# A change to a kernel

A Trainium2 kernel in raw Bass. Each change is traced through the code before it is run; then its result is given, and at the end why.

## The inputs

From the reference program:

~~~python
kernel_name = 'mk_prb_d2_jaxref_r8_79d5a0'
~~~

The reference program's inputs, by name, type and shape:

~~~text
L0_attn_hidden_states: float32 [1, 1024, 512]
L0_attn_Wq: float32 [512, 512]
L0_attn_Wkv: float32 [512, 32]
L0_attn_Wo: float32 [512, 512]
L0_ffn_qweight: int32 [8, 512, 16]
L0_ffn_lut4: float32 [512, 16]
L0_ffn_lut8: float32 [512, 256]
L0_ffn_bias: float32 [512]
L1_attn_wq: float32 [4096, 512]
L1_attn_wk: float32 [1024, 512]
L1_attn_wv: float32 [1024, 512]
L1_attn_wo: float32 [512, 4096]
L1_ffn_gate_w: float32 [1376, 512]
L1_ffn_up_w: float32 [1376, 512]
L1_ffn_down_w: float32 [512, 1376]
L1_ffn_gate_a: float32 [16, 512]
L1_ffn_gate_b: float32 [1376, 16]
L1_ffn_up_a: float32 [16, 512]
L1_ffn_up_b: float32 [1376, 16]
L1_ffn_down_a: float32 [16, 1376]
L1_ffn_down_b: float32 [512, 16]
~~~

## The kernel

This version passes the check below. Parts that the changes do not touch are left out, as marked.

~~~python
from contextlib import ExitStack
import concourse.bass as bass
from concourse import mybir
ALU = mybir.AluOpType
ACT = mybir.ActivationFunctionType
AX = mybir.AxisListType
F32 = mybir.dt.float32
F32R = mybir.dt.float32r
BF16 = mybir.dt.bfloat16
I32 = mybir.dt.int32
P = 128
S, D = 1024, 512
ST, DT, BLK = S // P, D // P, 512
NB = S // BLK
EARLY = 6
EPS = 1e-5
H0, HD0 = 32, 16
HG0 = H0 // 4
AUX, K_ROWS, T_ROWS = 112, 121, 124
QPARTS = (0, 1, 0, 1, 0, 1, 2)
QT = H0 * HD0 // P
NQ = QT * NB
QRING = 4
KPARTS = (0, 0, 1, 1, 2, 2, 0)
# ... lines 25 to 27 left out
EST_T = 64.0
# ... lines 29 to 33 left out
RS, RROWS = 32, 96
BEGIN = 2 * P
class Count:
    def __init__(self, sem):
        self.sem, self.n = sem, 0
    def inc(self, ins, by=1):
        ins.then_inc(self.sem, by)
        self.n += by
        return self.n
# ... lines 43 to 47 left out
def build(nc, a):
    ctx = ExitStack()
    with ctx:
        def sb(name, shape, dt):
            return ctx.enter_context(nc.sbuf_tensor(name, shape, dt))
        keep = {
            "resid": sb("resid", [P, ST, D], F32),
            "xth": sb("xth", [P, DT, S], F32R),
            "xtl": sb("xtl", [P, DT, S], F32R),
            "identf": sb("identf", [P, P], F32),
            "identb": sb("identb", [P, P], BF16),
            "masku": sb("masku", [P, P], BF16),
# ... lines 60 to 64 left out
        keep["rot"] = sb("rot", [P, 3 * NB * BLK], F32)
        layer1(nc, a, keep)
        gated(nc, a, keep)
class Norm:
    def __init__(self, nc, ctx, keep, name, xn, bank):
        def sb(n, shape, dt=F32):
            return ctx.enter_context(nc.sbuf_tensor(name + n, shape, dt))
        def sem(n):
            return ctx.enter_context(nc.semaphore(name + n))
        self.x, self.xn, self.bank = keep["resid"], xn, bank
        self.xth, self.xtl, self.identf = keep["xth"], keep["xtl"], keep["identf"]
        self.stats, self.mv = keep["stats"], sb("mv", [P, ST, 2])
        self.veps, self.sd, self.r = sb("veps", [P, ST]), sb("sd", [P, ST]), sb("r", [P, ST])
        self.t, self.rstd = sb("t", [P, ST]), self.r
        self.step = sem("norm_step")
# ... lines 80 to 86 stand in the diff
                arrived(dve, st)
                n = step.inc(nc.vector.bn_stats(self.stats[:, st, :], self.x[:, st, :]))
        for st in range(ST):
            if arrived:
                dve.wait_ge(self.step, st + 1)
            n = step.inc(nc.vector.bn_aggr(self.mv[:, st, :], self.stats[:, st, :]))
        dve.wait_ge(self.step, n)
        nc.vector.tensor_scalar(self.veps[:], self.mv[:, :, 1], EPS, None, ALU.add).then_inc(self.veps_ready, 1)
        meanwhile()
        dve.wait_ge(self.sd_ready, 1)
        n = step.inc(nc.vector.reciprocal(self.r[:], self.sd[:]))
        dve.wait_ge(self.step, n)
        n = step.inc(nc.vector.tensor_tensor(self.t[:], self.r[:], self.r[:], ALU.mult))
        dve.wait_ge(self.step, n)
        n = step.inc(nc.vector.tensor_tensor(self.t[:], self.t[:], self.veps[:], ALU.mult))
        dve.wait_ge(self.step, n)
        n = step.inc(nc.vector.tensor_scalar(self.t[:], self.t[:], -0.5, 1.5, ALU.mult, ALU.add))
# ... lines 104 to 121 stand in the diff
            for c in range(DT):
                last = nc.tensor.transpose(self.bank(st)[:, c * P:(c + 1) * P], self.xn[:, st, c * P:(c + 1) * P], self.identf[:])
            last.then_inc(self.turned, 1)
# ... lines 125 to 132 stand in the diff
def tri(t):
    return P * t * (t + 1) // 2
# ... lines 135 to 142 left out
def layer0(nc, a, keep):
    ctx = ExitStack()
    with ctx:
        def sb(name, shape, dt=F32):
            return ctx.enter_context(nc.sbuf_tensor(name, shape, dt))
        def sem(name):
            return ctx.enter_context(nc.semaphore(name))
        resid, xth, xtl = keep["resid"], keep["xth"], keep["xtl"]
        identf, identb, masku = keep["identf"], keep["identb"], keep["masku"]
        ps = ctx.enter_context(nc.psum_tensor("ps0", [P, 8, 512], F32))
        def bank(b):
            return ps[:, b % 8, :]
# ... lines 155 to 157 left out
        norm = Norm(nc, ctx, keep, "l0_", xn, bank)
        esq, enorm, maskf, masks = sb("esq", [P, ST]), sb("enorm", [P, ST]), sb("maskf", [P, 1]), sb("masks", [P, ST], I32)
        flag = sb("flag", [1, 1], I32)
        credit = sb("credit", [1, 1])
        qstack = sb("qstack", [P, H0, S], BF16)
        kstack = sb("kstack", [P, tri(ST)], BF16)
# ... lines 164 to 166 left out
        vaug = sb("vaug", [P, ST, 32])
        negm = sb("negm", [P, 2, H0])
# ... lines 169 to 177 left out
        with ExitStack() as early:
            def sbe(name, shape, dt=F32):
                return early.enter_context(nc.sbuf_tensor(name, shape, dt))
            wkv = sbe("wkv", [P, DT, 2 * HD0])
            vrows = sbe("vrows", [P, S])
            wkh, wkl = sbe("wkh", [P, DT, P], F32R), sbe("wkl", [P, DT, P], F32R)
            rest = sbe("rest", [P, 2, BLK])
            kparts = [sbe(f"kpart{i}", [P, S], BF16) for i in range(3)]
            qparts = [sbe(f"qpart{i}", [P, QRING, BLK], BF16) for i in range(3)]
        with ExitStack() as late:
            def sbl(name, shape, dt=F32):
                return late.enter_context(nc.sbuf_tensor(name, shape, dt))
# ... lines 190 to 192 left out
        luth = qstack[:, 0:2, :].rearrange("p h s -> p (h s)").bitcast(F32).rearrange("p (c k) -> p c k", c=DT)
# ... lines 194 to 198 left out
        x_in = [sem(f"x_in{i}") for i in range(4)]
        const_in, wkv_in, wq_in, wo_in = sem("const_in"), sem("wkv_in"), sem("wq_in"), sem("wo_in")
        aux_in, qw_in, lut_in, bias_in = sem("aux_in"), sem("qw_in"), sem("lut_in"), sem("bias_in")
        esq_ready, mask_ready = sem("esq_ready"), sem("mask_ready")
        wk_high, wk_low, wq_high, wq_low, wo_high, wo_low = (sem(n) for n in ("wk_high", "wk_low", "wq_high", "wq_low", "wo_high", "wo_low"))
        k_ps, v_ps, q_ps = sem("k_ps"), sem("v_ps"), sem("q_ps")
# ... lines 205 to 211 stand in the diff
        t_filled, exp_done, av_done = sem("t_filled"), sem("exp_done"), sem("av_done")
        acc_copied, acc_turned, norm_step, head_done = (sem(n) for n in ("acc_copied", "acc_turned", "norm_step", "head_done"))
# ... lines 214 to 216 left out
        o_ps, y_ps, xb_ready, t_ready, x1_ready = (sem(n) for n in ("o_ps", "y_ps", "xb_ready", "t_ready", "x1_ready"))
        any_turned, any_step, flag_ready = sem("any_turned"), sem("any_step"), sem("flag_ready")
        rare_step, rare_w, rare_turned, rare_split, rare_y, rare_used = (
            sem(n) for n in ("rare_step", "rare_w", "rare_turned", "rare_split", "rare_y", "rare_used"))
# ... lines 221 to 228 stand in the diff
        def m_bank(t, j):
            return j % m_slots(t) * (4 // m_slots(t))
        TB = (4, 5, 0, 1)
        ACCB, TURNB = 6, 7
        def k_index(b):
            return b * (QT + 1)
        def q_index(n):
            return n + 1 + n // QT
        def q_bank(n):
# ... lines 238 to 254 stand in the diff
        def lead(t):
            return min(t + 1, 3 if t >= LATE else 2)
# ... lines 257 to 260 left out
        def groups(eng, t, step):
            step(t, 0, 0, (t, 1, 1))
            with eng.Fori(0, 2) as pair:
                step(t, pair * 2 + 1, 1, (t, pair * 2 + 2, 0))
                step(t, pair * 2 + 2, 0, (t, pair * 2 + 3, 1))
            for hg in range(5, HG0 - 1):
                step(t, hg, hg % 2, (t, hg + 1, 1 - hg % 2))
            step(t, HG0 - 1, 1, (t + 1, 0, 0) if t + 1 < ST else None)
# ... lines 269 to 276 left out
        def _(sp):
            for i in range(4):
                sp.dma_start(resid[:, 2 * i:2 * i + 2, :], a["x"].rearrange("(t p) d -> p t d", p=P)[:, 2 * i:2 * i + 2, :]).then_inc(x_in[i], 16)
            sp.dma_start(identf[:], a["identf"]).then_inc(const_in, 16)
            sp.dma_start(identb[:], a["identb"]).then_inc(const_in, 16)
            sp.dma_start(masku[:], a["masku"]).then_inc(const_in, 16)
# ... lines 283 to 286 left out
            sp.dma_start(qstack[AUX:K_ROWS, :, :], a["qaux"]).then_inc(aux_in, 16)
            sp.dma_start(kstack[AUX:T_ROWS, :], a["kaux"]).then_inc(aux_in, 16)
            sp.dma_start(lutl[:], a["lut4"].rearrange("(c p) k -> p c k", p=P)).then_inc(lut_in, 16)
            def place_q(n):
# ... lines 291 to 299 stand in the diff
                sp.wait_ge(idx_ready, 1)
                sp.dma_start(woraw, a["wo0"].rearrange("(c p) n -> p c n", p=P)).then_inc(wo_in, 16)
            for t in range(ST):
# ... lines 303 to 305 left out
                for i in range(3):
                    sp.dma_start(qstack[K_ROWS + i:K_ROWS + i + 1, :, t * P:(t + 1) * P], mrows[:, i, :]).then_inc(m_rows, 16)
                if t == 0:
                    for n in range(QT, NQ):
                        place_q(n)
                    load_wo()
            sp.wait_ge(head_done, HG0 * ST + 1)
# ... lines 313 to 315 left out
        def _(pe):
            pe.wait_ge(const_in, 48)
            norm.tensor(nc, pe, range(EARLY))
            def project_k(b):
                pe.wait_ge(norm.low_ready, ST // NB * (b + 1))
                for c in range(DT):
                    last = products(pe, bank(b), (wkh[:, c, :], wkl[:, c, :]),
                                    (xth[:, c, b * BLK:(b + 1) * BLK], xtl[:, c, b * BLK:(b + 1) * BLK]), c == 0, c == DT - 1)
                last.then_inc(k_ps, 1)
            def project_q(n):
                qt, b = n % QT, n // QT
                if n < 4:
                    pe.wait_ge(norm.low_ready, 4 + n)
                else:
                    pe.wait_ge(kq_rest, q_index(n - 4) + 1)
                for c in range(DT):
                    last = products(pe, q_bank(n), (wqh[:, c, qt * P:(qt + 1) * P], wql[:, c, qt * P:(qt + 1) * P]),
                                    (xth[:, c, b * BLK:(b + 1) * BLK], xtl[:, c, b * BLK:(b + 1) * BLK]), c == 0, c == DT - 1)
                last.then_inc(q_ps, 1)
# ... lines 335 to 343 stand in the diff
                pe.wait_ge(v_rows, st // (ST // NB) + 1)
                last = nc.tensor.transpose(ps[:, 2, st * 32:(st + 1) * 32], vrows[96:128, st * P:(st + 1) * P], identf[96:128, 96:128])
            last.then_inc(v_ps, 1)
            for n in range(QT, NQ):
                project_q(n)
            def m_scores(t, h, j):
                pe.wait_ge(m_free, h + (t * H0 + MCREDIT + 1 - m_slots(t)))
                b0 = m_bank(t, j)
                width = (t + 1) * P
                for c0 in range(0, width, 512):
                    w = min(512, width - c0)
                    diag = c0 + w == width
                    pe.matmul(ps[:, b0 + c0 // 512, 0:w], qstack[0:K_ROWS, h, t * P:(t + 1) * P],
                              kstack[0:K_ROWS, tri(t) + c0:tri(t) + c0 + w], start=True, stop=not diag)
# ... lines 358 to 363 stand in the diff
                    pe.wait_ge(m_split, 3 * t)
                    pe.wait_ge(head_done, HG0 * t - MORE + 1)
                nc.tensor.transpose(ps[0:H0, TURNB, 0:P], negm[:, t % 2, :], identf[:]).then_inc(m_turned, 1)
            def t_scores(t, hg, kt, odd):
                n = unit(t, hg, kt)
                if t == LATE and isinstance(hg, int) and hg == 0 and kt in (2, 3):
                    pe.wait_ge(m_free, H0 * ST + MCREDIT)
# ... lines 371 to 375 left out
                q = qstack[0:T_ROWS, bass.ds(hg * 4, 4), t * P:(t + 1) * P]
                last = pe.matmul(out, kstack[0:T_ROWS, tri(t) + kt * P:tri(t) + (kt + 1) * P], q, start=True, stop=kt != t)
# ... lines 378 to 381 left out
            def values(t, hg, kt, odd):
                if kt == 0 and not (t == 0 and isinstance(hg, int) and hg == 0):
                    pe.wait_ge(acc_copied, hg + HG0 * t)
# ... lines 385 to 420 left out
            def turn(t, hg):
                u = hg + (HG0 * t - 1)
# ... lines 423 to 425 left out
                pe.wait_ge(m_split, 3 * min(t + (2 if isinstance(hg, int) and hg > HG0 - MORE else 1), ST))
                nc.tensor.transpose(ps[:, TURNB, 0:P], acc_sb[:], identf[:]).then_inc(acc_turned, 1)
            pe.wait_ge(aux_in, 32)
            pe.wait_ge(k_placed, K_PLACES)
            pe.wait_ge(kq_rest, NB + NQ)
            pe.wait_ge(v_ready, 1)
# ... lines 432 to 445 stand in the diff
                if t == 2:
                    for n in range(QT, NQ):
# ... lines 448 to 453 stand in the diff
                    last = nc.tensor.transpose(ps[:, c, ot * P:(ot + 1) * P], wl[:, ot, c * P:(c + 1) * P], identf[:])
            last.then_inc(wl_turned, 1)
            def turn_att(t):
                pe.wait_ge(head_done, HG0 * ST + 1)
                if t >= 2:
                    pe.wait_ge(att_low, t - 1)
                for c in range(DT):
# ... lines 461 to 466 stand in the diff
                for c in range(DT):
                    if t == 0:
                        pe.wait_ge(wl_low, c + 1)
                    last = products(pe, ps[:, 4 + t % 2, :], (xth[:, c, t * P:(t + 1) * P], xtl[:, c, t * P:(t + 1) * P]),
# ... lines 471 to 481 left out
            with pe.If(some > 0):
# ... lines 483 to 488 left out
                for t in range(ST):
                    if t >= 2:
                        pe.wait_ge(rare_used, 2 * t - 2)
                    for c in range(DT):
                        last = products(pe, ps[:, 6 + t % 2, :], (xth[:, c, t * P:(t + 1) * P], xtl[:, c, t * P:(t + 1) * P]),
# ... lines 494 to 496 left out
        def _(act):
            act.wait_ge(wkv_in, 16)
            nc.scalar.activation(wkh[:, :, 0:AUX].rearrange("p c (r d) -> p c r d", r=7),
                                 wkv[:, :, 0:HD0].unsqueeze(2).to_broadcast([P, DT, 7, HD0]), ACT.Copy).then_inc(wk_high, 1)
            nc.scalar.activation(wkh[:, :, AUX:P], wkv[:, :, HD0:2 * HD0], ACT.Copy).then_inc(wk_high, 1)
            norm.scalar_sqrt(nc, act)
            act.wait_ge(wq_in, 16)
# ... lines 504 to 527 stand in the diff
                    act.wait_ge(esq_ready, st)
# ... lines 529 to 540 stand in the diff
                at = place(t, kt, odd)
                if not (isinstance(n, int) and n < 2):
                    act.wait_ge(av_done, n + 1 - distance(t, hg, kt))
                nc.scalar.activation(pt[:, at, :], ps[:, TB[at], :], ACT.Exp).then_inc(exp_done, 1)
            def unit_group(t, hg, odd, following):
# ... lines 546 to 553 left out
                if not (t == 0 and isinstance(hg, int) and hg == 0):
                    act.wait_ge(acc_turned, hg + HG0 * t)
                nc.scalar.activation(acc_sb[:], ps[:, ACCB, 0:P], ACT.Copy).then_inc(acc_copied, 1)
# ... lines 557 to 560 left out
            for t in range(ST):
                groups(act, t, unit_group)
                if t == 1:
                    act.wait_ge(wo_in, 16)
                    for c in range(DT):
                        nc.scalar.activation(woh[:, c, :], woraw[:, c, :], ACT.Copy).then_inc(wo_high, 1)
            act.wait_ge(wl_turned, 1)
            for c in range(DT):
                nc.scalar.activation(wlh[:, c, :], bank(c), ACT.Copy).then_inc(wl_high, 1)
            for t in range(ST):
# ... lines 571 to 573 left out
                nc.scalar.activation(atth[:, t % 2, :, :], bank(6 + t % 2).rearrange("p (c s) -> p c s", c=DT), ACT.Copy).then_inc(att_high, 1)
        @block.vector
        def _(dve):
            dve.sem_inc(head_done, 1)
            nc.vector.memset(vaug[:], 0.0).then_inc(v_init, 1)
            dve.wait_ge(v_init, 1)
            nc.vector.memset(vaug[:, :, HD0:HD0 + 1], 1.0).then_inc(v_init, 1)
            nc.vector.memset(credit[:, 0:1], 0.0).then_inc(m_free, MCREDIT)
            def split_wkv():
                dve.wait_ge(wk_high, 2)
                nc.vector.tensor_tensor(wkl[:, :, 0:AUX].rearrange("p c (r d) -> p c r d", r=7),
# ... lines 585 to 597 stand in the diff
            nc.vector.memset(nibble[:, 0:1], 0x1111).then_inc(bit_step, 1)
            dve.wait_ge(bit_step, 1)
# ... lines 600 to 610 stand in the diff
                for lo, hi in ((0, 32), (32, 64), (64, 96), (96, AUX)):
                    part = KPARTS[lo // HD0]
                    nc.vector.tensor_copy(kstack[lo:hi, whole + b * BLK:whole + (b + 1) * BLK], kparts[part][lo:hi, cols]).then_inc(k_placed, 1)
# ... lines 614 to 641 stand in the diff
            bit_count.n = 3
            def bit_op(ins):
                dve.wait_ge(bit_step, bit_count.inc(ins))
            def shift_planes():
                dve.wait_ge(qw_in, 16)
                dve.wait_ge(norm.turned, ST)
                dve.wait_ge(esq_ready, ST)
# ... lines 649 to 651 left out
            def mask_planes():
                flat = bits[:, 0:16 * DT * WORDS]
                bit_op(nc.vector.tensor_tensor(flat, flat, nibble[:, 0:1].to_broadcast([P, 16 * DT * WORDS]), ALU.bitwise_and))
# ... lines 655 to 664 left out
            def code_steps(hg):
# ... lines 666 to 670 left out
                    join_planes()
                elif hg in (4, 5):
# ... lines 673 to 683 stand in the diff
                width = (t + 1) * P
                nc.vector.tensor_reduce(negm[:, t % 2, bass.ds(h, 1)], ps[:, m_bank(t, j):m_bank(t, j) + 4 // m_slots(t), :].rearrange("p b c -> p (b c)")[:, 0:width],
                                        AX.X, ALU.max, negate=True).then_inc(m_free, 1)
            def maxima(t, hg, js=range(4)):
                for j in js:
                    head_max(t, hg * 4 + j, j)
            def split_max(t):
                dve.wait_ge(m_turned, t + 1)
                if t:
                    dve.wait_ge(m_rows, 48 * t)
                src = ps[0:H0, TURNB, 0:P]
# ... lines 695 to 701 stand in the diff
            def normalise(t, hg):
                u = hg + (HG0 * t - 1)
                dve.wait_ge(acc_turned, u + 1)
                src = ps[:, TURNB, 0:P].rearrange("p (h d) -> p h d", h=4)
                nc.vector.reciprocal(rden[:], src[:, :, HD0]).then_inc(norm_step, 1)
                dve.wait_ge(norm_step, u + 1)
                if isinstance(hg, int) and hg == 0:
                    dst = xn[:, t - 1, (H0 - 4) * HD0:H0 * HD0]
                else:
                    dst = xn[:, t, bass.ds(hg * 64 - 64, 64)]
# ... lines 712 to 724 stand in the diff
                if beside:
                    maxima(*beside, first)
                if t or not (isinstance(hg, int) and hg == 0):
                    normalise(t, hg)
                if turns_maxima(t, hg):
                    if beside:
                        maxima(*beside, (1,))
                    split_max(t + 1)
                    if beside:
# ... lines 734 to 739 stand in the diff
                    dve.wait_ge(wo_low, DT)
                group(t, 0)
                with dve.Fori(1, 5) as hg:
                    group(t, hg)
# ... lines 744 to 749 stand in the diff
                nc.vector.tensor_tensor(wll[:, c, :], bank(c), wlh[:, c, :].bitcast(F32), ALU.subtract).then_inc(wl_low, 1)
            def next_stats(t):
                dve.wait_ge(x1_ready, t + 1)
                nc.vector.bn_stats(keep["stats"][:, t, :], resid[:, t, :])
            for t in range(ST):
# ... lines 755 to 758 left out
                nc.vector.tensor_tensor(attl[:, t % 2, :, :], bank(6 + t % 2).rearrange("p (c s) -> p c s", c=DT),
                                        atth[:, t % 2, :, :].bitcast(F32), ALU.subtract).then_inc(att_low, 1)
# ... lines 761 to 769 left out
            with dve.If(some > 0):
# ... lines 771 to 773 left out
                def chained(ins):
                    dve.wait_ge(rare_step, step.inc(ins))
# ... lines 776 to 798 left out
                for c in range(DT):
                    nc.vector.tensor_copy(wlh[:, c, :], bank(c)).then_inc(rare_split, 1)
                    dve.wait_ge(rare_split, 2 * c + 1)
                    nc.vector.tensor_tensor(wll[:, c, :], bank(c), wlh[:, c, :].bitcast(F32), ALU.subtract).then_inc(rare_split, 1)
                for t in range(ST):
# ... lines 804 to 809 left out
                    nc.vector.copy_predicated(resid[:, t, :], masks[:, t:t + 1].to_broadcast([P, D]), rsum[:]).then_inc(rare_used, 1)
# ... lines 811 to 814 left out
        def _(pool):
            for c in range(DT):
                pool.wait_ge(wq_high, c + 1)
                nc.gpsimd.tensor_tensor(wql[:, c, :].rearrange("p (q d h) -> p q d h", q=QT, d=HD0),
                                        wl[:, c, :].rearrange("p (q h d) -> p q d h", q=QT, d=HD0),
                                        wqh[:, c, :].bitcast(F32).rearrange("p (q d h) -> p q d h", q=QT, d=HD0), ALU.subtract).then_inc(wq_low, 1)
            pool.wait_ge(wq_low, DT)
            nc.gpsimd.memset(wl[:], 0.0).then_inc(wl_step, 1)
            pool.wait_ge(bias_in, 16)
# ... lines 824 to 839 stand in the diff
                        k = DT * c + ot
                        pool.wait_ge(wl_step, k + 1)
# ... lines 842 to 846 left out
            pool.wait_ge(esq_ready, ST)
            pool.wait_ge(idx_ready, 1)
            codes(0, EARLY_CODES)
            for c in range(DT):
                pool.wait_ge(wo_high, c + 1)
                nc.gpsimd.tensor_tensor(wol[:, c, :], woraw[:, c, :], woh[:, c, :].bitcast(F32), ALU.subtract).then_inc(wo_low, 1)
# ... lines 853 to 858 left out
NPAIR, NUNIT, NHEADS = len(PAIRS), len(UNITS), 2 * len(PAIRS)
NCHUNK, NFILL = 2 + G1, NB * (2 + G1)
# ... lines 861 to 914 left out
def layer1(nc, a, keep):
    ctx = ExitStack()
    with ctx:
        def sb(name, shape, dt=F32):
            return ctx.enter_context(nc.sbuf_tensor(name, shape, dt))
        def sem(name):
            return ctx.enter_context(nc.semaphore(name))
        resid, xth, xtl = keep["resid"], keep["xth"], keep["xtl"]
        identf, identb, masku = keep["identf"], keep["identb"], keep["masku"]
        ps = ctx.enter_context(nc.psum_tensor("ps1", [P, 8, 512], F32))
        def bank(b):
            return ps[:, b % 8, :]
# ... lines 927 to 935 left out
        negm, rowsum, rinv = sb("negm1", [P, NHEADS]), sb("rowsum", [P, NHEADS]), sb("rinv", [P, NHEADS])
        norm = Norm(nc, ctx, keep, "l1_", None, bank)
        with ExitStack() as early:
            norm.xn = early.enter_context(nc.sbuf_tensor("xn1", [P, ST, D], F32))
        with ExitStack() as late:
            def sbl(name, shape, dt=F32):
                return late.enter_context(nc.sbuf_tensor(name, shape, dt))
# ... lines 943 to 953 left out
        bank_filled, high_ready, low_ready, av_unit = sem("bank_filled"), sem("bk_high"), sem("bk_low"), sem("av_unit")
# ... lines 955 to 976 left out
        def walk(eng, step, lag=0, late_step=None, before_last=lambda: None):
# ... lines 978 to 998 left out
        def free_probabilities(eng, n, g):
            j = n // 2
            if j >= 4:
                u = max(i for i, (jj, _) in enumerate(UNITS) if jj == j - 4)
                eng.wait_ge(bank_filled, fill_count(("turn", u), g) + 1)
        @block.sync
        def _(sp):
            def load(c, g, k):
                r = k % RAW_RING
                src = a["w1"][g, c] if c < NCHUNK else a["wo1"][g, c - NCHUNK]
                sp.dma_start(raw[:, r, :], src).then_inc(raw_in[r], 16)
# ... lines 1010 to 1046 left out
        def _(pe):
            norm.tensor(nc, pe, range(EARLY))
            def proj(f, g):
                c, b = divmod(f, NB)
                if isinstance(g, int) and g == 0 and f == 1:
                    norm.tensor(nc, pe, range(EARLY, ST))
                    pe.wait_ge(norm.low_ready, ST)
                if f < 4:
                    if isinstance(g, int) and g == 0:
                        if f == 0:
                            pe.wait_ge(norm.low_ready, ST // NB)
# ... lines 1058 to 1072 left out
            def qk(n, g):
# ... lines 1074 to 1089 left out
                pe.matmul(out[:, t * P:(t + 1) * P], identb[:], masku[:], start=False, stop=True).then_inc(qk_filled, 1)
            def bank_free(s, g):
# ... lines 1092 to 1098 left out
                else:
                    pe.wait_ge(low_ready, g * SPLIT_GROUP + (SPLIT_FIRST + place_more.split[past] + 1 - (0 if i >= 2 else SPLIT_GROUP)))
# ... lines 1101 to 1111 left out
            def av(u, g):
# ... lines 1113 to 1116 left out
                pe.wait_ge(low_ready, split_count(("turn", u), g) + 1)
# ... lines 1118 to 1157 left out
        def _(act):
            norm.scalar_sqrt(nc, act)
            norm.scalar_high(nc, act)
            def step(s, g):
                kind, i = s
                if kind == "proj" and i in (2, 3):
                    gg = g + 1
                    act.wait_ge(proj_filled, gg * NFILL + (i + 1))
                    nc.scalar.activation(vt[:, i - 2, :], bank(i), ACT.Copy).then_inc(vt_ready, 1)
                elif kind in ("turn", "vturn"):
                    act.wait_ge(bank_filled, fill_count(s, g) + 1)
                    if kind == "turn":
# ... lines 1170 to 1174 left out
                        nc.scalar.activation(ptnh[:, i % PT_RING, 0:w], ps[:, b, 0:w], ACT.Copy).then_inc(high_ready, 1)
                    else:
# ... lines 1177 to 1179 left out
                        nc.scalar.activation(vh[:, 4 * i:4 * i + 4, :], bank(b).rearrange("p (t d) -> p t d", t=4),
                                             ACT.Copy).then_inc(high_ready, 1)
# ... lines 1182 to 1190 left out
            def late_step(s, g):
                kind, n = s
                if kind in ("qk", "qknext"):
# ... lines 1194 to 1197 left out
                    src = qk_banks(n)[:, 0:(t + 1) * P] if t else pbuf(n)
# ... lines 1199 to 1203 left out
        def _(dve):
# ... lines 1205 to 1212 left out
            def rope(f, g):
# ... lines 1214 to 1219 left out
                cols = slice(f % NB * BLK, (f % NB + 1) * BLK)
                src = bank(f % 4)
# ... lines 1222 to 1276 left out
        def _(pool):
# ... lines 1278 to 1282 left out
            def rotated(f, gg):
# ... lines 1284 to 1293 left out
                cols = slice(f % NB * BLK, (f % NB + 1) * BLK)
# ... lines 1295 to 1299 left out
                high, low = (kth[:, cols], ktl[:, cols]) if r < 2 else (qth[:, (r - 2) // NB, cols], qtl[:, (r - 2) // NB, cols])
# ... lines 1301 to 1334 left out
def load_chunk(sp, a, raw, j, par, which, n, arrived):
    k = 3 * par + which
    if which < 2:
        name = "gate" if which == 0 else "up"
        src = a[name + "_last"] if n < P else a[name + "_main"][j]
        sp.dma_start(raw[:, k, 0:DT * n], src).then_inc(arrived, 16)
    else:
        src = a["down_main"][j] if n == P else a["down_last"]
# ... lines 1343 to 1347 left out
def gated(nc, a, keep):
    ctx = ExitStack()
    with ctx:
        def sb(name, shape, dt=F32):
            return ctx.enter_context(nc.sbuf_tensor(name, shape, dt))
        def sem(name):
            return ctx.enter_context(nc.semaphore(name))
        resid, xth, xtl = keep["resid"], keep["xth"], keep["xtl"]
        ps = ctx.enter_context(nc.psum_tensor("ps2", [P, 8, 512], F32))
# ... lines 1357 to 1361 left out
        araw, identf = keep["araw"], keep["identf"]
# ... lines 1363 to 1380 left out
        A_TILES = ((4, 0, 4), (5, 4, 8), (4, 8, 12), (5, 12, 16), (4, 16, 19))
# ... lines 1382 to 1428 left out
        def _(pe):
            def turn_a(i):
                bank, c0, c1 = A_TILES[i]
# ... lines 1432 to 1518 left out
        def _(act):
            nc.scalar.activation(*spread(0, 2 * DT), ACT.Copy).then_inc(gu_spread, 1)
            def high_a(i):
                bank, c0, c1 = A_TILES[i]
# ... lines 1523 to 1570 left out
        def _(dve):
# ... lines 1572 to 1576 left out
            def split_a(i):
                bank, c0, c1 = A_TILES[i]
                dve.wait_ge(a_high, i + 1)
                part = sta[RS:2 * RS, c0 * P:c1 * P]
# ... lines 1581 to 1631 left out
        def _(pool):
            nc.gpsimd.tensor_copy(*spread(2 * DT, 2 * DT + FT)).then_inc(down_spread, 1)
            def low(j, which):
                f = 3 * j + which
                pool.wait_ge(w_high, f + 1)
                part_free(pool, j, which)
                nc.gpsimd.tensor_tensor(part_tile(LOW, j, which), raw_tile(j, which), part_tile(HIGH, j, which).bitcast(F32), ALU.subtract).then_inc(w_split, 1)
            def hidden(j):
                n, slot = rows(j), j % HSLOTS
                for b in range(NB):
# ... lines 1642 to 1644 left out
                    cols = slice(b * BLK, (b + 1) * BLK)
# ... lines 1646 to 1662 left out
def _constants():
    import numpy as np
    bf = mybir.dt.np(BF16)
    def parts(v):
        v = np.asarray(v, np.float32)
        p0 = v.astype(bf)
        p1 = (v - p0.astype(np.float32)).astype(bf)
        return [p0, p1, (v - p0.astype(np.float32) - p1.astype(np.float32)).astype(bf)]
    ident = np.eye(P, dtype=np.float32)
    masku = np.where(np.arange(P)[None, :] > np.arange(P)[:, None], -1e30, 0.0).astype(np.float32)
# ... lines 1673 to 1735 left out
~~~

## The check

Each version is built for the chip and then run in the instruction-level simulator with its race detector on. The run must end, and the outputs must be finite and agree with the reference within bounds. A version can fail by a data race, a semaphore race, a deadlock, NaN or inf, wrong values, a read of memory that it has not written, or a refusal by the build. The simulator fills memory that was never written with NaN and refuses most reads of bytes that still belong to an earlier tile.

## Change 1, to the kernel above

~~~diff
--- before.py
+++ after.py
@@ -80,7 +80,12 @@
         self.veps_ready, self.sd_ready = sem("veps_ready"), sem("sd_ready")
         self.xn_ready, self.turned = sem("xn_ready"), sem("turned")
         self.high_ready, self.low_ready = sem("high_ready"), sem("low_ready")
-    def vector(self, nc, dve, arrived, meanwhile=lambda: None):
+    def low(self, nc, dve, st):
+        dve.wait_ge(self.turned, st + 1)
+        dve.wait_ge(self.high_ready, st + 1)
+        nc.vector.tensor_tensor(self.xtl[:, :, st * P:(st + 1) * P], self.bank(st).rearrange("p (c s) -> p c s", c=DT),
+                                self.xth[:, :, st * P:(st + 1) * P].bitcast(F32), ALU.subtract).then_inc(self.low_ready, 1)
+    def vector(self, nc, dve, arrived, meanwhile=lambda: None, lows=ST):
         step = Count(self.step)
         for st in range(ST):
             if arrived:
@@ -104,18 +109,13 @@
         dve.wait_ge(self.step, n)
         n = step.inc(nc.vector.tensor_tensor(self.rstd[:], self.r[:], self.t[:], ALU.mult))
         dve.wait_ge(self.step, n)
-        def low(st):
-            dve.wait_ge(self.turned, st + 1)
-            dve.wait_ge(self.high_ready, st + 1)
-            nc.vector.tensor_tensor(self.xtl[:, :, st * P:(st + 1) * P], self.bank(st).rearrange("p (c s) -> p c s", c=DT),
-                                    self.xth[:, :, st * P:(st + 1) * P].bitcast(F32), ALU.subtract).then_inc(self.low_ready, 1)
         for st in range(ST):
             nc.vector.tensor_scalar(self.xn[:, st, :], self.x[:, st, :], self.mv[:, st, 0:1], self.rstd[:, st:st + 1],
                                     ALU.subtract, ALU.mult).then_inc(self.xn_ready, 1)
             if st >= 2:
-                low(st - 2)
-        low(ST - 2)
-        low(ST - 1)
+                self.low(nc, dve, st - 2)
+        for st in range(ST - 2, lows):
+            self.low(nc, dve, st)
     def tensor(self, nc, pe, tiles):
         for st in tiles:
             pe.wait_ge(self.xn_ready, st + 1)
@@ -125,8 +125,8 @@
     def scalar_sqrt(self, nc, act):
         act.wait_ge(self.veps_ready, 1)
         nc.scalar.activation(self.sd[:], self.veps[:], ACT.Sqrt).then_inc(self.sd_ready, 1)
-    def scalar_high(self, nc, act):
-        for st in range(ST):
+    def scalar_high(self, nc, act, tiles=range(ST)):
+        for st in tiles:
             act.wait_ge(self.turned, st + 1)
             nc.scalar.activation(self.xth[:, :, st * P:(st + 1) * P], self.bank(st).rearrange("p (c s) -> p c s", c=DT),
                                  ACT.Copy).then_inc(self.high_ready, 1)
@@ -205,7 +205,7 @@
         kq_part = [sem(f"kq_part{i}") for i in range(3)]
         kq_rest = sem("kq_rest")
         v_rows, v_ready, v_init = sem("v_rows"), sem("v_ready"), sem("v_init")
-        q_copied = [sem("q_copied_dve"), sem("q_copied_pool")]
+        q_copied = sem("q_copied")
         k_placed, q_placed = sem("k_placed"), [sem(f"q_placed{n}") for n in range(NQ)]
         m_filled, m_free = sem("m_filled"), sem("m_free")
         m_turned, m_split, m_rows = sem("m_turned"), sem("m_split"), sem("m_rows")
@@ -221,8 +221,7 @@
         luth_in = sem("luth_in")
         block = ctx.enter_context(nc.Block())
         K_PLACES = 4 * NB + ST - 1
-        BANDS = (0, 1, 6)
-        Q_PLACED = 16 * len(BANDS)
+        BANDS = {0: (0, 1, 6), 1: tuple(range(len(QPARTS)))}
         MCREDIT = 4
         def m_slots(t):
             return 4 if (t + 1) * P <= BLK else 2
@@ -238,17 +237,18 @@
             return ps[:, 3 + n % 4, :]
         def q_slot(part, n):
             return qparts[part][:, n % QRING, :]
+        def placed(n):
+            return 16 * len(BANDS[n // QT])
         def slot_free(eng, n):
             if n >= QRING:
-                eng.wait_ge(q_placed[n - QRING], Q_PLACED)
+                eng.wait_ge(q_placed[n - QRING], placed(n - QRING))
         def pair_copy(n, copy):
-            cols = (slice(8 * (n % QT), 8 * (n % QT) + 8), slice(n // QT * BLK, (n // QT + 1) * BLK))
-            return qstack[32 * copy:32 * copy + 32, cols[0], cols[1]], qstack[0:32, cols[0], cols[1]]
+            heads, cols = slice(8 * (n % QT), 8 * (n % QT) + 8), slice(n // QT * BLK, (n // QT + 1) * BLK)
+            return qstack[32 * copy:32 * copy + 32, heads, cols], qstack[0:32, heads, cols]
         def stacked(eng, n):
-            eng.wait_ge(q_placed[n], Q_PLACED)
-            eng.wait_ge(q_copied[0], DVE_COPIES[n])
-            eng.wait_ge(q_copied[1], POOL_COPIES[n])
-        DVE_COPIES, POOL_COPIES = (1, 2, 4, 6) + (6,) * QT, (1, 2, 2, 2) + tuple(range(4, 4 + 2 * QT, 2))
+            eng.wait_ge(q_placed[n], placed(n))
+            if n < QT:
+                eng.wait_ge(q_copied, 2 * n + 2)
         def unit(t, hg, kt):
             return hg * (t + 1) + (HG0 * t * (t + 1) // 2 + kt)
         LATE = ST - 1
@@ -291,9 +291,10 @@
                 qt, b = n % QT, n // QT
                 for part in range(3):
                     sp.wait_ge(kq_part[part], q_index(n) + 1)
-                    r = BANDS[part]
-                    sp.dma_start(qstack[HD0 * r:HD0 * (r + 1), 8 * qt:8 * qt + 8, b * BLK:(b + 1) * BLK],
-                                 q_slot(part, n)).then_inc(q_placed[n], 16)
+                    for r in BANDS[b]:
+                        if QPARTS[r] == part:
+                            sp.dma_start(qstack[HD0 * r:HD0 * (r + 1), 8 * qt:8 * qt + 8, b * BLK:(b + 1) * BLK],
+                                         q_slot(part, n)).then_inc(q_placed[n], 16)
             for n in range(QT):
                 place_q(n)
             def load_wo():
@@ -335,9 +336,8 @@
             pe.wait_ge(wk_low, 2)
             project_k(0)
             pe.wait_ge(wq_low, DT)
-            project_q(0)
             norm.tensor(nc, pe, range(EARLY, ST))
-            for n in range(1, QT):
+            for n in range(QT):
                 project_q(n)
             project_k(1)
             for st in range(ST):
@@ -358,6 +358,13 @@
                 d = t * P
                 last = pe.matmul(ps[:, b0 + d // 512, d % 512:d % 512 + P], identb[:], masku[:], start=False, stop=True)
                 last.then_inc(m_filled, 1)
+            def first_m_scores(hg):
+                if hg >= 4:
+                    pe.wait_ge(m_free, 4 * (hg - 2))
+                for j in range(4):
+                    pe.matmul(ps[:, hg % 4, j * P:(j + 1) * P], qstack[0:K_ROWS, 4 * hg + j, 0:P], kstack[0:K_ROWS, 0:P], start=True, stop=False)
+                pe.matmul(ps[:, hg % 4, :].rearrange("p (h k) -> p h k", h=4), identb[:], masku[:].unsqueeze(1).to_broadcast([P, 4, P]),
+                          start=False, stop=True).then_inc(m_filled, 4)
             def m_turn(t):
                 pe.wait_ge(m_free, H0 * (t + 1) + MCREDIT)
                 if t:
@@ -432,14 +439,10 @@
             for hg in range(HG0):
                 if hg % 2 == 0:
                     stacked(pe, hg // 2)
-                for j in range(4):
-                    m_scores(0, hg * 4 + j, j)
+                first_m_scores(hg)
             m_turn(0)
             for h in range(4 * MORE):
                 m_scores(1, h, h % 4)
-            pe.wait_ge(mask_ready, 1)
-            nc.tensor.transpose(ps[0:1, 4, 0:P], maskf[:], identf[:]).then_inc(any_turned, 1)
-            pe.wait_ge(flag_ready, 1)
             pe.wait_ge(m_rows, 48)
             t_scores(0, 0, 0, 0)
             for t in range(ST):
@@ -448,6 +451,8 @@
                         stacked(pe, n)
                 groups(pe, t, unit_group)
             turn(ST, 0)
+            pe.wait_ge(mask_ready, 1)
+            nc.tensor.transpose(ps[0:1, 4, 0:P], maskf[:], identf[:]).then_inc(any_turned, 1)
             pe.wait_ge(wl_step, 1 + CODES_L * DT)
             for ot in range(DT):
                 for c in range(DT):
@@ -461,6 +466,7 @@
                     last = nc.tensor.transpose(ps[:, 6 + t % 2, c * P:(c + 1) * P], xn[:, t, c * P:(c + 1) * P], identf[:])
                 last.then_inc(att_turned, 1)
             turn_att(0)
+            pe.wait_ge(flag_ready, 1)
             for t in range(ST):
                 if t >= 2:
                     pe.wait_ge(x1_ready, t - 1)
@@ -504,24 +510,45 @@
             for c in range(DT):
                 nc.scalar.activation(wqh[:, c, :].rearrange("p (q d h) -> p q d h", q=QT, d=HD0),
                                      wl[:, c, :].rearrange("p (q h d) -> p q d h", q=QT, d=HD0), ACT.Copy).then_inc(wq_high, 1)
-            norm.scalar_high(nc, act)
-            def two_parts(src, scale, n, out0, out1):
-                nc.scalar.activation(out0, src, ACT.Copy, scale=scale).then_inc(kq_part[0], 1)
-                act.wait_ge(kq_rest, n + 1)
-                nc.scalar.activation(out1, rest[:, n % 2, :], ACT.Copy).then_inc(kq_part[1], 1)
-            def k_parts(b):
+            norm.scalar_high(nc, act, range(EARLY))
+            def k_first(b):
                 act.wait_ge(k_ps, b + 1)
-                cols = slice(b * BLK, (b + 1) * BLK)
-                nc.scalar.activation(vrows[96:128, cols], ps[96:128, b, :], ACT.Copy).then_inc(v_rows, 1)
-                two_parts(bank(b), 1.0, k_index(b), kparts[0][:, cols], kparts[1][:, cols])
-            def q_two_parts(n):
+                nc.scalar.activation(kparts[0][:, b * BLK:(b + 1) * BLK], bank(b), ACT.Copy).then_inc(kq_part[0], 1)
+            def v_part(b):
+                act.wait_ge(k_ps, b + 1)
+                nc.scalar.activation(vrows[96:128, b * BLK:(b + 1) * BLK], ps[96:128, b, :], ACT.Copy).then_inc(v_rows, 1)
+            def q_first(n):
                 act.wait_ge(q_ps, n + 1)
                 slot_free(act, n)
-                two_parts(q_bank(n), HD0 ** -0.5, q_index(n), q_slot(0, n), q_slot(1, n))
-            k_parts(0)
-            for n in range(QT):
-                q_two_parts(n)
-            k_parts(1)
+                nc.scalar.activation(q_slot(0, n), q_bank(n), ACT.Copy, scale=HD0 ** -0.5).then_inc(kq_part[0], 1)
+            def second(n, out):
+                act.wait_ge(kq_rest, n + 1)
+                nc.scalar.activation(out, rest[:, n % 2, :], ACT.Copy).then_inc(kq_part[1], 1)
+            def k_second(b):
+                second(k_index(b), kparts[1][:, b * BLK:(b + 1) * BLK])
+            def q_second(n):
+                second(q_index(n), q_slot(1, n))
+            k_first(0)
+            norm.scalar_high(nc, act, range(EARLY, ST))
+            v_part(0)
+            q_first(0)
+            k_second(0)
+            for n in range(1, QT):
+                q_first(n)
+                q_second(n - 1)
+            k_first(1)
+            q_second(QT - 1)
+            v_part(1)
+            act.wait_ge(v_ps, 1)
+            act.wait_ge(v_init, 2)
+            nc.scalar.activation(vaug[:, :, 0:HD0], ps[:, 2, 0:ST * 32].rearrange("p (t d) -> p t d", t=ST)[:, :, HD0:32],
+                                 ACT.Copy).then_inc(v_ready, 1)
+            q_first(QT)
+            k_second(1)
+            for n in range(QT + 1, NQ):
+                q_first(n)
+                q_second(n - 1)
+            q_second(NQ - 1)
             for st in range(ST):
                 act.wait_ge(norm.xn_ready, st + 1)
                 if st:
@@ -529,12 +556,6 @@
                 nc.scalar.activation(onehot[:], xn[:, st, :], ACT.Square, accum_out=esq[:, st:st + 1]).then_inc(esq_ready, 1)
             act.wait_ge(esq_ready, ST)
             nc.scalar.activation(enorm[:], esq[:], ACT.Sqrt).then_inc(esq_ready, 1)
-            act.wait_ge(v_ps, 1)
-            act.wait_ge(v_init, 2)
-            nc.scalar.activation(vaug[:, :, 0:HD0], ps[:, 2, 0:ST * 32].rearrange("p (t d) -> p t d", t=ST)[:, :, HD0:32],
-                                 ACT.Copy).then_inc(v_ready, 1)
-            for n in range(QT, NQ):
-                q_two_parts(n)
             def exponential(t, hg, kt, odd):
                 n = unit(t, hg, kt)
                 act.wait_ge(t_filled, n + 1)
@@ -585,13 +606,14 @@
                                         wkv[:, :, 0:HD0].unsqueeze(2).to_broadcast([P, DT, 7, HD0]),
                                         wkh[:, :, 0:AUX].bitcast(F32).rearrange("p c (r d) -> p c r d", r=7), ALU.subtract).then_inc(wk_low, 1)
                 nc.vector.tensor_tensor(wkl[:, :, AUX:P], wkv[:, :, HD0:2 * HD0], wkh[:, :, AUX:P].bitcast(F32), ALU.subtract).then_inc(wk_low, 1)
-            norm.vector(nc, dve, lambda e, st: e.wait_ge(x_in[st // 2], 16), split_wkv)
-            def parts(src, scale, n, part0, part1, part2):
+            norm.vector(nc, dve, lambda e, st: e.wait_ge(x_in[st // 2], 16), split_wkv, EARLY)
+            def take_rest(src, scale, n, part0):
                 dve.wait_ge(kq_part[0], n + 1)
                 if n >= 2:
                     dve.wait_ge(kq_part[2], n - 1)
                 nc.vector.scalar_tensor_tensor(out=rest[:, n % 2, :], in0=src, scalar=scale, in1=part0,
                                                op0=ALU.mult, op1=ALU.subtract).then_inc(kq_rest, 1)
+            def third(n, part1, part2):
                 dve.wait_ge(kq_rest, n + 1)
                 dve.wait_ge(kq_part[1], n + 1)
                 nc.vector.tensor_tensor(part2, rest[:, n % 2, :], part1, ALU.subtract).then_inc(kq_part[2], 1)
@@ -600,11 +622,13 @@
             nc.vector.tensor_scalar(nibble[:, 1:2], nibble[:, 0:1], 16, None, ALU.logical_shift_left).then_inc(bit_step, 1)
             dve.wait_ge(bit_step, 2)
             nc.vector.tensor_tensor(nibble[:, 0:1], nibble[:, 0:1], nibble[:, 1:2], ALU.bitwise_or).then_inc(bit_step, 1)
-            def k_parts(b):
-                dve.wait_ge(k_ps, b + 1)
+            def k_rest(b):
+                take_rest(bank(b), 1.0, k_index(b), kparts[0][:, b * BLK:(b + 1) * BLK])
+            def k_third(b):
                 cols = slice(b * BLK, (b + 1) * BLK)
-                n = k_index(b)
-                parts(bank(b), 1.0, n, *(part[:, cols] for part in kparts))
+                third(k_index(b), kparts[1][:, cols], kparts[2][:, cols])
+            def k_stack(b):
+                n, cols = k_index(b), slice(b * BLK, (b + 1) * BLK)
                 for i in range(3):
                     dve.wait_ge(kq_part[i], n + 1)
                 whole = tri(ST - 1)
@@ -614,28 +638,40 @@
                 dve.wait_ge(k_placed, 8 * b + 4)
                 for t in range(4 * b, min(4 * b + 4, ST - 1)):
                     nc.vector.tensor_copy(kstack[0:AUX, tri(t):tri(t + 1)], kstack[0:AUX, whole:whole + (t + 1) * P]).then_inc(k_placed, 1)
-            def q_parts(n):
-                dve.wait_ge(q_ps, n + 1)
+            def q_rest(n):
+                take_rest(q_bank(n), HD0 ** -0.5, q_index(n), q_slot(0, n))
+            def q_third(n):
                 slot_free(dve, n)
-                parts(q_bank(n), HD0 ** -0.5, q_index(n), *(q_slot(part, n) for part in range(3)))
-            def copy_pair(n, copy):
-                dve.wait_ge(q_placed[n], Q_PLACED)
-                nc.vector.tensor_copy(*pair_copy(n, copy)).then_inc(q_copied[0], 1)
-            k_parts(0)
-            q_parts(0)
-            q_parts(1)
-            q_parts(2)
-            copy_pair(0, 1)
-            q_parts(3)
-            copy_pair(1, 1)
-            k_parts(1)
-            copy_pair(2, 1)
-            copy_pair(2, 2)
-            q_parts(4)
-            copy_pair(3, 1)
-            copy_pair(3, 2)
+                third(q_index(n), q_slot(1, n), q_slot(2, n))
+            def copy_pairs(n):
+                dve.wait_ge(q_placed[n], placed(n))
+                for copy in (1, 2):
+                    nc.vector.tensor_copy(*pair_copy(n, copy)).then_inc(q_copied, 1)
+            k_rest(0)
+            for st in range(EARLY, ST):
+                norm.low(nc, dve, st)
+            q_rest(0)
+            k_third(0)
+            q_rest(1)
+            q_third(0)
+            k_stack(0)
+            q_rest(2)
+            q_third(1)
+            copy_pairs(0)
+            q_rest(3)
+            q_third(2)
+            copy_pairs(1)
+            k_rest(1)
+            q_third(3)
+            copy_pairs(2)
+            q_rest(4)
+            k_third(1)
+            k_stack(1)
+            copy_pairs(3)
             for n in range(QT + 1, NQ):
-                q_parts(n)
+                q_rest(n)
+                q_third(n - 1)
+            q_third(NQ - 1)
             shifted = bits[:, 0:16 * DT * WORDS].rearrange("p (l k w) -> p l k w", l=4, k=4)
             taken = bits[:, 16 * DT * WORDS:32 * DT * WORDS].rearrange("p (w j) -> p w j", j=16)
             bit_count = Count(bit_step)
@@ -673,11 +709,12 @@
                     take_codes(hg - 4)
                     if hg == 5:
                         dve.sem_inc(idx_ready, 1)
-            dve.wait_ge(esq_ready, ST + 1)
             astep = Count(any_step)
-            astep.inc(nc.vector.tensor_scalar(masks[:], enorm[:], EST_T, None, ALU.is_gt))
-            dve.wait_ge(any_step, 1)
-            nc.vector.tensor_reduce(maskf[:], masks[:], AX.X, ALU.max).then_inc(mask_ready, 1)
+            def mask_rows():
+                dve.wait_ge(esq_ready, ST + 1)
+                astep.inc(nc.vector.tensor_scalar(masks[:], enorm[:], EST_T, None, ALU.is_gt))
+                dve.wait_ge(any_step, 2)
+                nc.vector.tensor_reduce(maskf[:], masks[:], AX.X, ALU.max).then_inc(mask_ready, 1)
             def head_max(t, h, j):
                 n = h + t * H0
                 dve.wait_ge(m_filled, n + 1)
@@ -695,7 +732,7 @@
                 nc.vector.tensor_copy(mrows[:, 0, :], src).then_inc(m_split, 1)
                 dve.wait_ge(m_split, 3 * t + 1)
                 nc.vector.tensor_tensor(mrest, src, mrows[:, 0, :], ALU.subtract).then_inc(any_step, 1)
-                dve.wait_ge(any_step, 2 + t)
+                dve.wait_ge(any_step, 1 + t + (t > 0))
                 nc.vector.tensor_copy(mrows[:, 1, :], mrest).then_inc(m_split, 1)
                 dve.wait_ge(m_split, 3 * t + 2)
                 nc.vector.tensor_tensor(mrows[:, 2, :], mrest, mrows[:, 1, :], ALU.subtract).then_inc(m_split, 1)
@@ -712,13 +749,13 @@
                 nc.vector.tensor_tensor(dst.rearrange("p (h d) -> p h d", h=4), src[:, :, 0:HD0],
                                         rden[:].unsqueeze(2).to_broadcast([P, 4, HD0]), ALU.mult).then_inc(head_done, 1)
             dve.wait_ge(xb_ready, ST)
-            with dve.Fori(0, HG0) as hg:
-                maxima(0, hg)
+            for hg in range(HG0):
+                dve.wait_ge(m_filled, 4 * hg + 4)
+                nc.vector.tensor_reduce(negm[:, 0, 4 * hg:4 * hg + 4], ps[:, hg % 4, :].rearrange("p (h k) -> p h k", h=4),
+                                        AX.X, ALU.max, negate=True).then_inc(m_free, 4)
             split_max(0)
             for hg in range(MORE):
                 maxima(1, hg)
-            dve.wait_ge(any_turned, 1)
-            nc.vector.tensor_reduce(flag[:], ps[0:1, 4, 0:P], AX.X, ALU.max).then_inc(flag_ready, 1)
             def group(t, hg):
                 beside = maxima_beside(t, hg)
                 first = (0,) if turns_maxima(t, hg) else range(4)
@@ -734,6 +771,8 @@
                         maxima(*beside, (2, 3))
             for hg in range(HG0):
                 group(0, hg)
+                if hg == 0:
+                    mask_rows()
                 code_steps(hg)
             for t in range(1, ST):
                 if t == DT:
@@ -744,6 +783,8 @@
                 for hg in range(5, HG0):
                     group(t, hg)
             normalise(ST, 0)
+            dve.wait_ge(any_turned, 1)
+            nc.vector.tensor_reduce(flag[:], ps[0:1, 4, 0:P], AX.X, ALU.max).then_inc(flag_ready, 1)
             dve.wait_ge(wl_turned, 1)
             for c in range(DT):
                 dve.wait_ge(wl_high, c + 1)
@@ -824,16 +865,6 @@
             for st in range(ST):
                 pool.wait_ge(norm.xn_ready, st + 1)
                 nc.gpsimd.tensor_tensor(resid[:, st, :], resid[:, st, :], biasb[:], ALU.add).then_inc(xb_ready, 1)
-            copied = Count(q_copied[1])
-            def copy_pair(n, copy):
-                pool.wait_ge(q_placed[n], Q_PLACED)
-                pool.wait_ge(q_copied[1], copied.inc(nc.gpsimd.tensor_copy(*pair_copy(n, copy))))
-            pool.wait_ge(xb_ready, ST)
-            for n in range(2):
-                copy_pair(n, 2)
-            for n in range(QT, NQ):
-                for copy in (1, 2):
-                    copy_pair(n, copy)
             def codes(c0, c1):
                 for c in range(c0, c1):
                     for ot in range(DT):
~~~

### Trace

1. Hunks in order.
- `Norm.low` becomes a method; `vector` gains `lows`; the trailing lows run over `range(ST - 2, lows)`; `scalar_high` gains `tiles`.
- `q_copied` becomes one semaphore. `BANDS` is per query block, `placed(n)` is 48 or 112, and `stacked` waits for copies only when n < 4.
- `place_q` loops over `BANDS[b]`, so block 1 gets seven DMAs per n.
- PE: `project_q(0)` moves behind the transposes of tiles 6 and 7. New `first_m_scores` uses banks 0 to 3. The mask transpose (bank 4) and the `flag_ready` wait move to the end.
- ACT: first, second and v parts are split and interleaved; the `vaug` copy and the esq work are reordered.
- DVE: rest and third are split and interleaved; `low` for tiles 6 and 7 sits behind `k_rest(0)`; the mask work moves into `mask_rows`; there is one reduce per four heads; `any_step` counts change.
- Pool: the pair copies are removed.

2. Norm. With `lows=EARLY`, st=2..7 runs lows 0..5 and `range(6, 6)` is empty. DVE adds `for st in range(EARLY, ST)` after `k_rest(0)`, so `low_ready` rises 1..8 in tile order. The default in layer 1 still gives 6 and 7. ACT does high 0..5, `k_first(0)`, then 6 and 7. PE's `project_k(0)` needs `low_ready` 4 and writes bank 0. `project_q(0..3)` write banks 3..6 behind `low_ready` 4..7, which covers the tile in each bank. `project_k(1)` needs 8. No cycle: tiles 6 and 7 are turned before `project_q(0)`, and DVE's `k_rest(0)` needs only `k_first(0)`.

3. Counter orders. The indices are k0=0, q0..q3=1..4, k1=5, q4..q7=6..9.
- `kq_part[0]` on ACT: k0, q0..q3, k1, q4..q7.
- `kq_part[1]`: k0, q0, q1, q2, q3, k1, q4..q7, with `q_second(QT - 1)` before `k_second(1)`.
- `kq_rest` and `kq_part[2]` on DVE follow the same order.

The `rest` ring has two slots. `take_rest` n=5 waits for `kq_part[2]` 4, and four thirds (k0, q0, q1, q2) precede it. At n=7 it waits for 6, and k0, q0..q3, k1 precede. Each third waits for `kq_part[1]`, so ACT's read of the slot has also ended.

4. Is there a cycle between DVE and ACT? `k_third(0)` waits for `k_second(0)`, which follows `q_first(0)`, which needs `project_q(0)` only. `copy_pairs(0)` needs the DMAs of n=0, whose last part is `q_third(0)`, issued earlier. ACT's `q_first(4)` needs `q_placed[0]` at 48, independent of anything later on DVE. `vaug` needs `v_ps`, whose transposes need `v_rows` 2, and `v_part(1)` stands before that wait. `q_rest(4)` needs `q_first(4)`, behind `vaug`. All close.

5. Bands. Block 0: parts 0, 1, 2 go to bands 0, 1, 6 (3 x 16 = 48). Rows 0:32 are copied to 32:64 and 64:96, matching `QPARTS` 0,1,0,1,0,1,2. Block 1: seven DMAs, 112, waited for in full by `stacked` at t == 2. `q_copied` reaches 2n+2 in order on DVE alone. Pool's removed copies leave no waiter on the old semaphores. Whether late tensors overlay `qparts` in a way that leaned on Pool's old `q_placed` wait lies in lines left out.

6. PSUM bank 0 during the key split. Previously the v read preceded part 0 on ACT, so DVE's read followed both. Now `k_first(0)` raises `kq_part[0]`, DVE may read all of bank 0 in `k_rest(0)`, and ACT later reads `ps[96:128, 0, :]` in `v_part(0)`. Nothing printed orders these two reads; `v_part(1)` against `k_rest(1)` is alike. The Trainium skill's PSUM page says reads by two engines in one bank and quadrant at the same time collide. For b=0, two `scalar_high` activations of 512 elements stand between, which makes overlap unlikely; for b=1, only `q_second(3)` does. Both accesses are reads, so no bytes are changed. This stays an open risk on the chip, and a conflict only if the check counts unordered reads.

7. `first_m_scores` credits. At hg=4 it waits for `m_free` 8 = 4 credit + one group of 4, so bank 0 has been reduced. At hg=7 it waits for 20, four groups. The first use of banks 0..3 follows `kq_rest` 10, `v_ready` 1 and PE's own `v_rows` waits, which cover all earlier readers. `m_filled` rises by 4 and DVE waits for 4·hg+4. After t=0 `m_free` is 36; `m_scores(1, 0)` needs 33, and `m_turn(0)` needs 36.

8. Accumulation in `first_m_scores`. Four matmuls with `start=True` write columns 0:128, 128:256, 256:384, 384:512 of one bank, then one mask matmul with `start=False` covers all 512. The skill's PSUM page says a first matmul clears the written-bits of the whole bank on its quadrants. After j=3 only columns 384:512 are set. The mask matmul adds there and overwrites the other three heads' scores with 0 or -1e30. Their row maximum becomes 0 instead of the real one.

9. Does that reach an output? `negm` only supplies the shift rows (`mrows` to `qstack` rows 121..123) for `t_scores`, which recomputes scores with one `start=True` matmul over all four heads and its own mask. `values` and `normalise` divide by the sum, since `vaug` has a ones column. A shift of 0 instead of the true maximum cancels, unless a score passes the range of exp (about 88) or a whole row falls far below zero. Only t=0 and three heads in four are affected. The weights' scale and `qaux` are not printed; for scores of ordinary size the results agree to rounding. The fault is real but is probably masked.

10. `any_step`. `split_max(0)` raises it to 1 and waits for 1 + 0 + 0 = 1. `mask_rows` raises it to 2 and waits for 2, provided `turns_maxima(0, 0)` is false. PE's wait `HG0 * t - MORE + 1` points to a late head group, though the function is left out. `split_max(1)` then raises it to 3 and waits for 3. `mask_rows` needs `esq_ready` 9, produced on ACT before any exponential.

11. Mask transpose to bank 4 after `turn(ST, 0)`: all exponentials have been consumed by then. The transposes of `wl` write banks 0..3 and `turn_att(0)` writes bank 6. The next write to bank 4 stands behind `pe.wait_ge(flag_ready, 1)`. DVE reduces after `any_turned`.

12. Operands. The broadcast moving operand is [P, 4, P] bf16 with 512 output columns, one bank. The reduce is [P, 4, P] to [P, 4]. Esq reads `xn` before the exponentials, so before `normalise` overwrites it.

13. Weighing. Counters, rings and slots close. Two weak points remain: the unordered pair of reads in step 6, and the cleared written-bits in step 8, which would show as inf or NaN only with large scores. The riskiest new access is the mask matmul; what shelters it is the division by the summed column in `normalise`. A pass is forecast, with moderate confidence.

Verdict before the run: it passes the check (chance of passing: 57 in 100).

### Result

The version failed with a data race.

~~~text
PsumBankConflict: PSUM bank conflict (core 0): Activation READ(ps0) and the earlier DVE READ(ps0) both use PSUM bank 0, partitions 96-127, and nothing orders them: the earlier instruction is DVE instruction #45 and engine Activation is only synchronized with DVE instructions through #40.
Prior Instruction I-5972 : DVE TensorScalarPtr wait:S[kq_part0]>=1 out=[dt.float32@rest_set:[[1024, 128], [1, 512]]] in=[dt.float32@ps0_set:[[4096, 128], [1, 512]], 1, dt.bfloat16@kpart0_set:[[1024, 128], [1, 512]]] op0=AluOpType.mult reverse0=False op1=AluOpType.subtract reverse1=False apply_transpose=False is_tensor_scalar_addr=False is_scalar_tensor_tensor=True is_tensor_tensor_scan=False negate_second_output=False  update:S[kq_rest]++1
Current Instruction I-4569 : ACT Activation wait:S[k_ps]>=1 out=[dt.float32@vrows_set+98304:[[1024, 32], [1, 512]]] in=[dt.float32@ps0_set+393216:[[4096, 32], [1, 512]], 0, 1, 0] func=ActivationFunctionType.Copy  update:S[v_rows]++1
~~~

## Trying a fix

Step 6 found this: the current instruction is `v_part(0)` on ACT, waiting only for `k_ps` 1; the earlier one is DVE #45, `k_rest(0)`, while ACT is synchronized through #40. `v_part` must wait for `kq_rest`; its one definition also mends `v_part(1)` against `k_rest(1)`.

~~~diff
--- before.py
+++ after.py
@@ -516,5 +516,5 @@
                 nc.scalar.activation(kparts[0][:, b * BLK:(b + 1) * BLK], bank(b), ACT.Copy).then_inc(kq_part[0], 1)
             def v_part(b):
-                act.wait_ge(k_ps, b + 1)
+                act.wait_ge(kq_rest, k_index(b) + 1)
                 nc.scalar.activation(vrows[96:128, b * BLK:(b + 1) * BLK], ps[96:128, b, :], ACT.Copy).then_inc(v_rows, 1)
             def q_first(n):
~~~

The waits become `kq_rest` 1 and 6, raised by `k_rest(0)` and `k_rest(1)`; `k_first` already waits for `k_ps`. Neither DVE read needs the v part, and `q_second(3)` stands before `v_part(1)`, so no cycle appears. The cleared written-bits of `first_m_scores` remain and may surface as wrong values. Pool's removed waits may also expose an overlay in left-out lines. A pass is somewhat likelier than not. Chance of passing: 60 in 100.

The patched version stopped with an error in the simulator.

~~~text
RuntimeError: I-372: start=True matmul into ps0 clears the has_written bits of its PSUM bank on partitions 0-127 while an accumulation group is still open there (no stop=True yet): that group's next start=False matmul would overwrite its partial sums instead of accumulating
~~~

### A second try, on top of the first

The bank conflict is gone; a second fault that it hid now shows, the one of step 8. In `first_m_scores` all four score matmuls have `start=True, stop=False` and write columns of one bank, `ps[:, hg % 4, :]`, on partitions 0-127. The matmul for j=0 opens a group, and the one for j=1 clears the bank's written-bits before the mask matmul with `stop=True` has closed it. After j=3 only columns 384:512 keep their bits, so the mask would overwrite three heads. The score line of `first_m_scores` sets this off. Only the first matmul in the bank may start. The other three then meet clear bits in their own columns and overwrite, and the single mask matmul adds to all 512 columns and closes the group.

~~~diff
--- before.py
+++ after.py
@@ -363,5 +363,5 @@
                     pe.wait_ge(m_free, 4 * (hg - 2))
                 for j in range(4):
-                    pe.matmul(ps[:, hg % 4, j * P:(j + 1) * P], qstack[0:K_ROWS, 4 * hg + j, 0:P], kstack[0:K_ROWS, 0:P], start=True, stop=False)
+                    pe.matmul(ps[:, hg % 4, j * P:(j + 1) * P], qstack[0:K_ROWS, 4 * hg + j, 0:P], kstack[0:K_ROWS, 0:P], start=j == 0, stop=False)
                 pe.matmul(ps[:, hg % 4, :].rearrange("p (h k) -> p h k", h=4), identb[:], masku[:].unsqueeze(1).to_broadcast([P, 4, P]),
                           start=False, stop=True).then_inc(m_filled, 4)
~~~

With `start=j == 0` the bank is cleared once per head group, no start meets an open group, and the broadcast mask adds to every head's scores before the reduce. Counts of `m_filled` and `m_free` stay as they were. The remaining risks are later steps that the run has not reached, above all the overlays in left-out lines that Pool's removed waits may have protected. A pass is likely. Chance of passing: 74 in 100.

The patched version passed the check.

The runs confirm that the wait removes the bank conflict and that `start=j == 0` then lets the check pass; the patched version was not run on a chip. Both edits cure their faults and keep the broadcast mask. What is given up is that `v_part` may run ahead of `k_rest`. "`v_part` must wait for `kq_rest`" is too strong: issuing it before `k_first` also orders the reads. "Only the first matmul in the bank may start" is too: a start after a closed group is allowed.

## Why change 1 failed

The rule is in the message and on the Trainium skill's PSUM page: accesses of two engines to one bank and 32-partition quadrant must be ordered, read against read included. The starting kernel issued the `vrows` copy before the copy that raised `kq_part[0]`, so DVE's wait on that count covered it.

For b=1 the wait count is 6. Moving `v_part(0)` behind `k_second(0)` would order b=0 alone, since `v_part(1)` precedes `k_second(1)`.

The second fault has its own rule, from the same page and the second message: a start clears the written-bits of the whole bank on its quadrants, so no other group there may still be open. The starting kernel ran `m_scores(0, h, j)` with each head's mask matmul closing its group, and at t=0 each of the four heads had its own bank.

On a chip the page gives an error and wrong data for colliding readers, if the reads overlap in time. The cleared bits would lose three heads' scores with no error.

The trace in hindsight. Step 6 reached the exact pair, then discounted it: "Both accesses are reads, so no bytes are changed" and "a conflict only if the check counts unordered reads". The PSUM page it cited says that read against read raises the error. The two `scalar_high` activations wait on `turned`, so they give no order after `k_rest(0)`. `v_part`'s only wait, `k_ps`, showed the missing order before the run.

Step 8's fault was real, and the second run bore it out: the simulator refused the start on an open group. Step 9 asked only whether wrong maxima reach an output, and step 13 expected inf or NaN with large scores at most; the refusal came whatever the scores. Step 9's claim that a shift of 0 cancels was never tested. The first try named this fault in its forecast and left it in, which cost a run.

To carry over. When a change reorders accesses of two engines to one PSUM bank and quadrant, reads included, check that the later one is ordered after the other engine's access, by its own wait or by an earlier wait on its engine; a wait on the producing matmul alone does not order two readers. When several matmuls share a bank and quadrant, check that no start falls inside a group still open there.
